# A change to a kernel

A Trainium2 kernel in raw Bass. Each change is traced through the code before it is run; then its result is given, and at the end why.

## The inputs

The reference program's inputs, by name, type and shape:

~~~text
x: float32 [32, 64, 128]
ctx_1024: float32 [32, 1601, 128]
mask_BxS2_bf1: bool [32, 1601]
L0_xattn_self_out_w: float32 [128, 128]
L0_xattn_self_out_b: float32 [128]
L0_xattn_cross_in_w: float32 [384, 128]
L0_xattn_cross_in_b: float32 [384]
L0_xattn_cross_out_w: float32 [128, 128]
L0_xattn_cross_out_b: float32 [128]
L0_xattn_ln1_g: float32 [128]
L0_xattn_ln1_b: float32 [128]
L0_xattn_ln2_g: float32 [128]
L0_xattn_ln2_b: float32 [128]
L0_xattn_ln3_g: float32 [128]
L0_xattn_ln3_b: float32 [128]
L0_xattn_ffn_w1: float32 [512, 128]
L0_xattn_ffn_b1: float32 [512]
L0_xattn_ffn_w2: float32 [128, 512]
L0_xattn_ffn_b2: float32 [128]
L0_attn_Wq: float32 [128, 128]
L0_attn_Wk: float32 [128, 128]
L0_attn_Wv: float32 [128, 128]
L0_attn_Wo: float32 [128, 128]
L0_attn_fmq_w: float32 [16, 16]
L0_attn_fmq_b: float32 [16]
L0_attn_fmk_w: float32 [16, 16]
L0_attn_fmk_b: float32 [16]
L0_attn_rms_w: float32 [16]
L0_ffn_Wr: float32 [128, 8]
L0_ffn_br: float32 [8]
L0_ffn_W1: float32 [8, 128, 192]
L0_ffn_b1: float32 [8, 192]
L0_ffn_W2: float32 [8, 192, 128]
L0_ffn_b2: float32 [8, 128]
L1_xattn_Wq: float32 [1024, 128]
L1_xattn_Wkv: float32 [2048, 128]
L1_xattn_Wout: float32 [128, 1024]
L1_xattn_b_out: float32 [128]
L1_attn_wq: float32 [128, 128]
L1_attn_bq: float32 [128]
L1_attn_wk: float32 [128, 128]
L1_attn_bk: float32 [128]
L1_attn_wv: float32 [128, 128]
L1_attn_bv: float32 [128]
L1_attn_wg: float32 [128, 128]
L1_attn_bg: float32 [128]
L1_attn_wo: float32 [128, 128]
L1_attn_bo: float32 [128]
L1_attn_wd: float32 [16, 128]
L1_attn_bd: float32 [16]
L1_attn_gamma: float32 [128]
L1_attn_beta: float32 [128]
L1_ffn_Wr: float32 [128, 8]
L1_ffn_br: float32 [8]
L1_ffn_W1: float32 [8, 128, 512]
L1_ffn_b1: float32 [8, 512]
L1_ffn_W2: float32 [8, 128, 512]
L1_ffn_b2: float32 [8, 512]
L1_ffn_W3: float32 [8, 512, 128]
L1_ffn_b3: float32 [8, 128]
~~~

## The kernel

This version passes the check below. Parts that the changes do not touch are left out, as marked.

~~~python
from contextlib import ExitStack
import numpy as np
import concourse.bass as bass
from concourse import mybir
P = 128
B, L, D = 32, 64, 128
S = 1601
PAIRS = B // 2
G = 4
GROUPS = PAIRS // G
H = 16
HD = D // H
HP = H // 2
LH = 8
LD = D // LH
XD = 64
# ... lines 17 to 19 left out
E = 8
# ... lines 21 to 23 left out
U1 = E * F1 // P
FT = F2 // P
# ... lines 26 to 32 left out
KL = S - (KT - 1) * P
F32 = mybir.dt.float32
BF16 = mybir.dt.bfloat16
F16 = mybir.dt.float16
U8 = mybir.dt.uint8
# ... lines 38 to 44 stand in the diff
        at[name] = (n, w)
        n += w
    return at, n
W_ITEMS = [("self_out", D), ("c_wq", 4 * P), ("c_wk", P), ("c_wv", D), ("c_out", D), ("ffn1", F0), ("ffn2", F0),
           ("l_wq", D), ("l_wk", D), ("l_wv", D), ("l_wo", D), ("l_fq", D), ("l_fk", D),
           ("r1", E), ("r2", E), ("m1_b1", U1), ("m2_b1", E * FT), ("m2_b2", E * FT),
           ("a_wq", D), ("a_wqT", D), ("a_wk", D), ("a_wkT", D), ("a_wv", D), ("a_wg", D), ("a_wd", H), ("a_wo", D),
           ("c_bq", 4), ("c_bk", 1), ("c_bv", 1), ("ffn_b1", F0 // P), ("l_bq", 1), ("l_bk", 1), ("ln1_gc", 1), ("ln1_bc", 1), ("c_out_bc", 1), ("ln2_gc", 1), ("ln2_bc", 1), ("ffn_b2c", 1), ("a_bq", 1), ("a_bk", 1)]
W_AT, W_N = layout(W_ITEMS)
R_ITEMS = [("self_out_b", D),
           ("ln3_g", D), ("ln3_b", D), ("rms", D), ("x_b", D), ("a_bv", D), ("a_bg", D),
           ("a_bd", H), ("a_bo", D), ("a_g", D), ("a_b", D), ("br1", E), ("br2", E)]
R_AT, R_N = layout(R_ITEMS)
C_ITEMS = [("ident", P), ("head8", H), ("head16", LH), ("stack", L), ("half", 2), ("avg64", P), ("avg512", P),
# ... lines 59 to 112 left out
class Stage:
    pass
def build(nc, A, out, stages=STAGES):
    ctx = ExitStack()
    with ctx:
        c = Shared()
        c.nc, c.A, c.out = nc, A, out
        c.sem = lambda name: ctx.enter_context(nc.semaphore(name))
        sb = lambda name, shape, dt=F32: ctx.enter_context(nc.sbuf_tensor(name, shape, dt))
        c.ps = ctx.enter_context(nc.psum_tensor("banks", [P, 8, 512], F32))
        c.w = sb("weights", [P, W_N])
        c.r = sb("rows", [P, R_N])
# ... lines 125 to 127 left out
        c.xT = sb("xT", [P, PAIRS + 1, D])
        c.o = sb("o", [P, PAIRS, D])
        c.fold = sb("fold", [P, H, D])
        c.foldv = sb("foldv", [P, H, D])
# ... lines 132 to 139 left out
        def W(name, a=0, b=None):
            s, n = W_AT[name]
            return c.w[:, s + a:s + (n if b is None else b)]
        def R(name):
            s, n = R_AT[name]
            return c.r[:, s:s + n]
        def C(name, a=0, b=None):
            s, n = C_AT[name]
            return c.c[:, s + a:s + (n if b is None else b)]
        c.W, c.R, c.C = W, R, C
# ... lines 150 to 156 stand in the diff
            left -= len(segment)
            sems = []
            def new_sem(name):
                sems.append(nc.alloc_semaphore(name=name))
                return sems[-1]
# ... lines 162 to 167 left out
def run_segment(c, parts, last):
    nc = c.nc
    before = []
    for m in parts:
        m.before, before = before, m.after
    with nc.Block() as block:
# ... lines 174 to 182 left out
        def _(sp):
            run("sp", sp)
            if last:
                for s, v in before:
                    sp.wait_ge(s, v)
                sp.dma_start(c.out.rearrange("(i b) l d -> (b l) i d", b=2), c.x[:]).then_inc(c.stored, 16)
                sp.wait_ge(c.stored, 16)
# ... lines 190 to 204 left out
    def f32(self, *shape):
        n = int(np.prod(shape))
        v = self.c.arena[:, self.at:self.at + n]
        self.at += n
        assert self.at <= self.c.ARENA, self.at
        if len(shape) > 1:
            names = "abcdef"[:len(shape)]
            v = v.rearrange(f"p ({' '.join(names)}) -> p {' '.join(names)}", **dict(zip(names[1:], shape[1:])))
        return v
# ... lines 214 to 228 left out
def spread(ap, n, axis=2):
    if axis == 2:
        return ap.unsqueeze(2).to_broadcast([P, ap.shape[1], n])
    return ap.unsqueeze(1).to_broadcast([P, n, ap.shape[1]])
def setup(c):
    A = c.A
    m = Stage()
    constant = c.sem("constants_set")
    def sp(eng):
        eng.dma_start(c.w[:], A["weights"]).then_inc(c.loaded, 16)
        eng.dma_start(c.r[:], A["rows"]).then_inc(c.loaded, 16)
        eng.dma_start(c.c[:], A["consts"]).then_inc(c.loaded, 16)
        eng.dma_start(c.x[:], A["x"].rearrange("(i b) l d -> (b l) i d", b=2)).then_inc(c.loaded, 16)
    def pool(eng):
        eng.memset(c.xT[:, PAIRS, :], 0.0).then_inc(constant, 1)
        eng.memset(c.one[:], 1.0).then_inc(constant, 1)
        eng.memset(c.dec[:], -5.0 * LN2).then_inc(constant, 1)
        eng.memset(c.eps[:], EPS).then_inc(constant, 1)
        eng.memset(c.power[:], -0.5).then_inc(constant, 1)
    m.engines = dict(sp=sp, pool=pool)
    m.after = [(c.loaded, 64), (constant, 5)]
    return m
def settle(c, dve):
    n = c.spared % 64
    dve.memset(c.spare[:, n:n + 1], 0.0)
    c.spared += 1
def wait_if(eng, sem, value):
    if value > 0:
        eng.wait_ge(sem, value)
class Norm:
    def __init__(self, c, k, name, affine=None):
        self.c, self.affine = c, affine
        self.stats = k.f32(G, 6)
        self.mv = k.f32(G, 2)
        self.rstd = k.f32(G, 1)
        self.s_stats, self.s_mv, self.s_rstd = (c.sem(f"{name}_{n}") for n in ("stats", "mean_var", "rstd"))
        self.log = k.f32(G)
        self.s_log = c.sem(f"{name}_log")
        self.ready = c.sem(f"{name}_ready")
        if affine:
            self.s_n, self.s_g = c.sem(f"{name}_normed"), c.sem(f"{name}_scaled")
    def dve(self, eng, g, src, dst, wait=None):
        for j in range(G):
            if wait:
                wait(j)
            eng.bn_stats(self.stats[:, j, :], src(j)).then_inc(self.s_stats, 1)
        for j in range(G):
            eng.wait_ge(self.s_stats, nth(g, j))
            settle(self.c, eng)
            eng.bn_aggr(self.mv[:, j, :], self.stats[:, j, :]).then_inc(self.s_mv, 1)
# ... lines 279 to 284 left out
        if self.affine:
            for j in range(G):
                eng.wait_ge(self.s_n, nth(g, j))
                eng.tensor_tensor(dst(j), dst(j), self.c.R(self.affine[0]), ALU.mult).then_inc(self.s_g, 1)
            for j in range(G):
                eng.wait_ge(self.s_g, nth(g, j))
                eng.tensor_tensor(dst(j), dst(j), self.c.R(self.affine[1]), ALU.add).then_inc(self.ready, 1)
    def act(self, eng, g):
        eng.wait_ge(self.s_mv, g * G + G)
        eng.activation(self.log, self.mv[:, :, 1], ACT.Ln, bias=self.c.eps[:, 0:1]).then_inc(self.s_log, 1)
        eng.wait_ge(self.s_log, g + 1)
        eng.activation(self.rstd[:, :, 0], self.log, ACT.Exp, scale=-0.5).then_inc(self.s_rstd, 1)
class Norms:
    def __init__(self, c, k, name):
        self.c = c
        self.stats, self.mv = k.f32(PAIRS, 6), k.f32(PAIRS, 2)
        self.var, self.rstd = k.f32(PAIRS), k.f32(PAIRS)
        self.s_stats, self.s_mv, self.s_var, self.s_rstd, self.ready = (
# ... lines 303 to 314 stand in the diff
            eng.wait_ge(self.s_mv, g * G + G)
            eng.tensor_tensor(self.var[:, r], self.mv[:, r, 1], self.c.eps[:].to_broadcast([P, G]), ALU.add).then_inc(self.s_var, 1)
            eng.wait_ge(self.s_var, g + 1)
            eng.tensor_tensor(self.rstd[:, r], self.var[:, r], self.c.power[:].to_broadcast([P, G]),
                              ALU.pow).then_inc(self.s_rstd, 1)
    def dve_apply(self, eng, g, src, dst):
        eng.wait_ge(self.s_rstd, g + 1)
        for i in range(g * G, g * G + G):
            eng.tensor_scalar(dst(i), src(i), self.mv[:, i, 0:1], self.rstd[:, i:i + 1], ALU.subtract,
                              ALU.mult).then_inc(self.ready, 1)
class Turn:
    def __init__(self, c, name):
        self.c = c
        self.ps, self.ready = c.sem(f"{name}_psum"), c.sem(f"{name}_ready")
    def pe(self, eng, g, src, bank, made):
        for j in range(G):
            eng.wait_ge(made, nth(g, j))
            eng.transpose(bank(j), src(j), self.c.C("ident")).then_inc(self.ps, 1)
    def act(self, eng, g, bank, dst, **kw):
        for j in range(G):
            eng.wait_ge(self.ps, nth(g, j))
            eng.activation(dst(j), bank(j), ACT.Identity if kw else ACT.Copy, **kw).then_inc(self.ready, 1)
class HeadMix:
    def __init__(self, c, k, name):
        self.c = c
        self.spread = k.f32(G, 2, H * L)
# ... lines 341 to 390 left out
    def act_turn(self, eng, g):
        c = self.c
        for j in range(G):
            eng.wait_ge(self.s_ptps, nth(g, j))
            eng.activation(self.pt[:, j, :].rearrange("p (x n) -> p x n", x=2), c.ps[:, 2 * j:2 * j + 2, :],
                           ACT.Copy).then_inc(self.s_pt, 1)
# ... lines 397 to 409 left out
def self_attention(c):
    m = Stage()
    k = Carver(c)
    N = PAIRS
    scale = D ** -0.5
    xn, on = c.o, c.y
# ... lines 416 to 422 left out
    stats, mv, var, rstd = k.f32(G, 6), k.f32(G, 2), k.f32(G), k.f32(G)
# ... lines 424 to 428 left out
    QUAD = (0, 2, 1, 3)
    LAST = N + 6
    def pe(eng):
        def scores(i, y):
            bank = 2 * (i % 2)
            at = slice(y * 4 * L, (y + 1) * 4 * L)
            if y == 0:
                wait_if(eng, s["marked"], i - 1)
                eng.wait_ge(s["xT"], i // G + 1)
# ... lines 438 to 446 left out
        def turn(i):
            wait_if(eng, s["probs"], i)
            if i == 0:
                eng.wait_ge(s["xT"], GROUPS)
# ... lines 451 to 458 left out
        def mix(i):
# ... lines 460 to 463 left out
            for n in range(HP):
                hp = 2 * QUAD[n // 2] + n % 2
# ... lines 466 to 575 left out
    def pool(eng):
        eng.memset(vals.rearrange("p i b h e d -> p (i b h e d)"), 0.0).then_inc(s["preset"], 1)
        eng.wait_ge(s["preset"], 1)
        for h2 in range(2):
            r = slice(h2 * L, (h2 + 1) * L)
            eng.memset(vals[r, :, :, :, h2, HD:HV].rearrange("p i b h d -> p (i b h) d"), 1.0).then_inc(s["preset"], 1)
        eng.wait_ge(s["preset"], 3)
        norms.pool(eng)
        for g in range(GROUPS):
            eng.wait_ge(s["mean_var"], 4 * g + 4)
            wait_if(eng, s["normed"], 4 * g)
            eng.tensor_tensor(var, mv[:, :, 1], c.eps[:].to_broadcast([P, G]), ALU.add).then_inc(s["var"], 1)
            eng.wait_ge(s["var"], g + 1)
            eng.tensor_tensor(rstd, var, c.power[:].to_broadcast([P, G]), ALU.pow).then_inc(s["rstd"], 1)
    def dve(eng):
# ... lines 591 to 593 left out
        def held(i, h):
# ... lines 595 to 618 left out
        def measure(g):
            eng.wait_ge(s["proj"], g + 1)
            for j in range(G):
                eng.bn_stats(stats[:, j, :], c.ps[:, 7, j * D:(j + 1) * D]).then_inc(s["stats"], 1)
            for j in range(G):
                eng.wait_ge(s["stats"], nth(g, j))
                settle(c, eng)
                eng.bn_aggr(mv[:, j, :], stats[:, j, :]).then_inc(s["mean_var"], 1)
# ... lines 627 to 644 left out
    m.engines = dict(pe=pe, dve=dve, act=act, pool=pool)
    m.after = [(s["yT"], GROUPS)]
    return m
def cross_attention_0(c):
# ... lines 649 to 658 left out
    qf, qt = k.f32(4, L), k.f32(4, L)
# ... lines 660 to 665 left out
    sem = lambda n: c.sem(f"x0_{n}")
# ... lines 667 to 671 left out
    q_ps, q_made, q_high, q_low, q_part, q_spread = (sem(f"q_{n}") for n in ("psum", "made", "high", "low", "part", "spread"))
# ... lines 673 to 677 left out
    o_ps, o_masked, s1_made, f_ps, f_rec, f_out = (sem(f"o_{n}") for n in (
        "psum", "masked", "summed", "final_psum", "recip", "out"))
    chunks = [(0, 512), (512, 1024), (1024, 1536), (1536, S)]
    UNITS = 4
    flat = lambda a: a.rearrange("p s q -> p (s q)")
    def later(i, v, by):
        return i + (v + by) // UNITS, (v + by) % UNITS
    def unit_no(i, v):
        return i * UNITS + v
# ... lines 687 to 689 left out
    def sp(eng):
# ... lines 691 to 721 left out
    def pool(eng):
# ... lines 723 to 731 left out
        def split_queries(i, b):
            n = i * 2 + b + 1
            eng.wait_ge(q_made, n)
            eng.tensor_tensor(flat(qhi), flat(qf), c.one[:].to_broadcast([P, 4 * L]), ALU.mult).then_inc(q_high, 1)
# ... lines 736 to 738 left out
            eng.tensor_tensor(qx, qf, qt, ALU.add).then_inc(q_part, 1)
# ... lines 740 to 754 left out
    def pe(eng):
        held = {}
        def take_bank7(until):
            if held["until"] is not None:
                eng.wait_ge(*held["until"])
            held["until"] = until
        def keys(i, b, n):
            take_bank7((k_copied, i * 8 + 4 * b + n + 1))
# ... lines 763 to 765 left out
            eng.matmul(c.ps[:, 7, 0:z - a], c.W("c_wk"), ctxT[:, b, a:z], start=True, stop=True).then_inc(k_ps, 1)
        def values(i, b, n):
            take_bank7((v_made, i * 8 + 4 * b + n + 1))
            for kt in range(4 * n, min(4 * n + 4, KT)):
                w = P if kt < KT - 1 else KL
                mm = eng.matmul(c.ps[0:w, 7, (kt % 4) * P:(kt % 4 + 1) * P], ctxT[:, b, kt * P:kt * P + w],
                                c.W("c_wv"), start=True, stop=True)
            mm.then_inc(v_ps, 1)
# ... lines 774 to 780 stand in the diff
            take_bank7((q4b_made, unit_no(i, v) + 1))
            eng.wait_ge(l_made, unit_no(i, v) + 1)
            for s2 in range(2):
                o = c.ps[:, 7, s2 * P:(s2 + 1) * P]
# ... lines 785 to 792 stand in the diff
                eng.matmul(c.ps[r, 7, at:at + L], c.C(a), s1, start=True, stop=False)
                mm = eng.matmul(c.ps[r, 7, at:at + L], c.C(b), om[:, 3, :], start=False, stop=True)
            mm.then_inc(f_ps, 1)
        def maxima(i, v, a):
            b, sh = v // 2, v % 2
            n = unit_no(i, v)
# ... lines 799 to 801 left out
            for rt in range(2):
                wait_if(eng, a_max, n * 14 + 2 * a + rt - 1)
                h = slice(rt * L, rt * L + L)
# ... lines 805 to 813 left out
        def scores(i, v, st):
            b, sh = v // 2, v % 2
            at = 7 * v + st
            if st == 0:
                eng.wait_ge(q4b_made, unit_no(i, v) + 1)
# ... lines 819 to 830 left out
        def mix(i, v, st):
# ... lines 832 to 834 left out
            if st == 0:
                wait_if(eng, o_masked, unit_no(i, v))
# ... lines 837 to 858 left out
        for a in range(STEPS):
            maxima(0, 0, a)
        queries(0, 1)
        shifts(0, 0)
        maxima(0, 1, 0)
        maxima(0, 1, 1)
        scores(0, 0, 0)
        scores(0, 0, 1)
        def body(i, more):
# ... lines 868 to 896 stand in the diff
        pairs(eng, body)
        final(PAIRS - 1, UNITS - 1)
    def dve(eng):
# ... lines 900 to 906 stand in the diff
            for rt in range(2):
                eng.wait_ge(a_ps, n * 14 + 2 * a + rt + 1)
                if a < 6:
                    o = mxp[:, v % 2, a // 3, rt, a % 3:a % 3 + 1]
                    s = c.ps[:, rt, :]
                else:
                    o = mxp[:, v % 2, :, rt, 3]
                    s = c.ps[:, rt, 0:2 * KL].rearrange("p (s n) -> p s n", n=KL)
                eng.tensor_reduce(o, s, AX, ALU.max).then_inc(a_max, 1)
        def spread_max(i, v):
            n = unit_no(i, v)
# ... lines 918 to 939 left out
        def final(i, v):
            n = unit_no(i, v)
            b, r = v // 2, slice(v % 2 * L, v % 2 * L + L)
            eng.wait_ge(f_ps, n + 1)
            eng.reciprocal(rd[r, :], c.ps[r, 7, L:2 * L]).then_inc(f_rec, 1)
            eng.wait_ge(f_rec, n + 1)
            eng.tensor_tensor(c.o[r, i, b * L:(b + 1) * L], c.ps[r, 7, 0:L], rd[r, :], ALU.mult).then_inc(f_out, 1)
        eng.tensor_copy(unit, c.C("ident")).then_inc(unit_made, 1)
# ... lines 948 to 955 left out
        queries(0, 1)
        add_shift(0, 0)
        maxima(0, 1, 0)
        maxima(0, 1, 1)
        def body(i, more):
            for v in range(UNITS):
                here = lambda by: more or v + by < UNITS
                old = i + v > 0
                for st in range(STEPS):
                    if st == 0 and old:
                        mask_mix(*later(i, v, -1))
                    if st < 5:
                        if here(1):
# ... lines 969 to 982 stand in the diff
    def act(eng):
        def keys(i, b, n):
            a, z = chunks[n]
            eng.wait_ge(k_ps, i * 8 + 4 * b + n + 1)
            wait_if(eng, k_split, i * 8 + 4 * b + n - 3)
            eng.activation(kf[:, a:z], c.ps[:, 7, 0:z - a], ACT.Identity, bias=c.W("c_bk")).then_inc(k_copied, 1)
        def values(i, b, n):
# ... lines 990 to 995 left out
            eng.activation(o, s, ACT.Copy).then_inc(v_made, 1)
        def exps(i, v, st):
# ... lines 998 to 1000 left out
            w, n = (P, 512) if st < STEPS - 1 else (KL, 256)
# ... lines 1002 to 1007 left out
        for n in range(4):
            keys(0, 1, n)
        def body(i, more):
            for v in range(UNITS):
# ... lines 1012 to 1019 stand in the diff
                        elif more:
                            keys(i + 1, v // 2, n)
        pairs(eng, body)
    m.engines = dict(sp=sp, pool=pool, pe=pe, dve=dve, act=act)
    m.after = [(f_out, PAIRS * UNITS)]
    return m
def rows(buf):
    return lambda j: buf[:, j, :]
def feed_forward(c):
    m = Stage()
    k = Carver(c)
# ... lines 1031 to 1034 left out
    stats, mv, var, rstd = k.f32(2, G, 6), k.f32(2, G, 2), k.f32(2, G), k.f32(2, G)
# ... lines 1036 to 1041 left out
    def pe(eng):
# ... lines 1043 to 1051 left out
        def turn(g):
# ... lines 1053 to 1085 left out
    def act(eng):
        def inputs(g):
            wait_if(eng, s["proj"], g - 1)
            eng.activation(oT[:, g % 2, :], grp(c.o, g), ACT.Identity, bias=c.W("c_bv")).then_inc(s["o_copied"], 1)
            eng.activation(xb[:, g % 2, :], grp(c.xT, g), ACT.Identity, bias=c.W("c_out_bc")).then_inc(s["xb"], 1)
        inputs(0)
        inputs(1)
        for g in range(GROUPS):
# ... lines 1094 to 1099 left out
            eng.activation(x2b[:, g % 2, :], x2T[:, g % 2, :], ACT.Identity, bias=c.W("ffn_b2c")).then_inc(s["x2b"], 1)
# ... lines 1101 to 1107 left out
    def pool(eng):
        def deviation(g, n, mv, var, rstd):
            eng.wait_ge(s["mean_var" + n], 4 * g + 4)
            eng.tensor_tensor(var[:, g % 2, :], mv[:, g % 2, :, 1], c.eps[:].to_broadcast([P, G]), ALU.add)\
               .then_inc(s["var" + n], 1)
            eng.wait_ge(s["var" + n], g + 1)
            eng.tensor_tensor(rstd[:, g % 2, :], var[:, g % 2, :], c.power[:].to_broadcast([P, G]), ALU.pow)\
               .then_inc(s["rstd" + n], 1)
        for g in range(GROUPS + 2):
            if g < GROUPS:
                deviation(g, "2", mv, var, rstd)
            if g >= 2:
                deviation(g - 2, "3", mv3, var3, rstd3)
    def dve(eng):
        def measure(g, bank, n, stats, mv):
            for j in range(G):
                eng.bn_stats(stats[:, g % 2, j, :], c.ps[:, bank, j * D:(j + 1) * D]).then_inc(s["stats" + n], 1)
            for j in range(G):
                eng.wait_ge(s["stats" + n], nth(g, j))
                settle(c, eng)
                eng.bn_aggr(mv[:, g % 2, j, :], stats[:, g % 2, j, :]).then_inc(s["mean_var" + n], 1)
# ... lines 1129 to 1156 left out
    m.engines = dict(pe=pe, dve=dve, act=act, pool=pool)
    m.after = [(s["x_ready"], GROUPS)]
    return m
def linear_attention(c):
    m = Stage()
    k = Carver(c)
    N = PAIRS
    xn, on = c.y, c.o
# ... lines 1165 to 1249 left out
    def act(eng):
        eng.wait_ge(s["fold_psum"], 1)
        eng.activation(wq, c.ps[:, 0, 0:D], ACT.Copy).then_inc(s["folded"], 1)
        eng.activation(wk, c.ps[:, 0, D:2 * D], ACT.Copy).then_inc(s["folded"], 1)
        eng.activation(nbk, c.W("l_bk"), ACT.Copy, scale=-1.0).then_inc(s["folded"], 1)
        for g in range(GROUPS):
            eng.wait_ge(s["turned"], g + 1)
            eng.activation(grp(c.xT, g), c.ps[:, 4 + g, :], ACT.Copy).then_inc(s["xT"], 1)
        eng.wait_ge(s["offsets"], 2)
        eng.wait_ge(s["folded"], 3)
# ... lines 1260 to 1270 left out
        eng.activation(lg, ss, ACT.Ln, scale=1.0 / LD, bias=c.eps[:, 0:1]).then_inc(s["logs"], 1)
        eng.wait_ge(s["logs"], 1)
        eng.activation(rr, lg, ACT.Exp, scale=-0.5).then_inc(s["rstd"], 1)
        for g in range(GROUPS):
            eng.wait_ge(s["oT_psum"], g + 1)
            eng.activation(oT[:, g, :], c.ps[:, g, :], ACT.Copy).then_inc(s["oT"], 1)
    def pool(eng):
        norms.pool(eng)
# ... lines 1279 to 1320 left out
    m.engines = dict(pe=pe, dve=dve, act=act, pool=pool)
    m.after = [(s["x_ready"], GROUPS)]
    return m
def mixture(c, layer):
# ... lines 1325 to 1327 left out
    N = PAIRS
    if layer == 1:
        w1, w2, w3 = k.f32(E * F1), None, k.f32(2 * E * D)
        units, bias, router, row = U1, "m1_b1", "r1", "br1"
        need = lambda e: [(3 * e // 2, 2 * e), (3 * e // 2 + 1, 2 * e + 1)]
    else:
        w1, w2, w3 = k.f32(E * F2), k.f32(E * F2), k.f32(E * FT * D)
        units, bias, router, row = E * FT, "m2_b1", "r2", "br2"
        need = lambda e: [(e * FT + f, e * FT + f) for f in range(FT)]
    bo = k.f32(G * D)
    xn = k.f32(N, D)
    stats, mv, var, rstd = k.f32(N, 6), k.f32(N, 2), k.f32(N), k.f32(N)
    lg, ex, sm, rs = k.f32(N, E), k.f32(N, E), k.f32(N), k.f32(N)
    NS = 6
    pr, rest, m8 = k.f32(N, E + NS), k.f32(N, E + NS), k.f32(N, 8)
    comb, combT = k.f32(N, E), k.f32(P)
    NH = 4
    hT = k.f32(NH, G * P)
    gate = k.f32(2, G * P) if layer == 2 else None
    names = ["w_loaded", "sentinels", "stats", "mean_var", "var", "rstd", "normed", "turned_psum", "xT", "logits", "biased",
# ... lines 1348 to 1353 stand in the diff
    def sp(eng):
# ... lines 1355 to 1360 stand in the diff
            for j in range(G):
                i = g * G + j
                eng.wait_ge(s["normed"], i + 1)
                mm = eng.transpose(c.ps[:, g, j * P:(j + 1) * P], xn[:, i, :], c.C("ident"))
            mm.then_inc(s["turned_psum"], 1)
        for g in range(GROUPS):
            eng.wait_ge(s["xT"], g + 1)
            for j in range(G):
                i = g * G + j
                mm = eng.matmul(c.ps[:, 6, i * E:(i + 1) * E], c.xT[:, i, :], c.W(router), start=True, stop=True)
        mm.then_inc(s["logits"], 1)
        eng.wait_ge(s["w_loaded"], 16 * nw)
        def hidden(g, u):
# ... lines 1374 to 1376 left out
            if layer == 1:
                eng.matmul(c.ps[:, n % 2, :], w1[:, w], xT(g), start=True, stop=True).then_inc(s["hidden_psum"], 1)
            else:
                bk = 2 * (n % 2)
                eng.matmul(c.ps[:, bk, :], w1[:, w], xT(g), start=True, stop=True)
                eng.matmul(c.ps[:, bk + 1, :], w2[:, w], xT(g), start=True, stop=True).then_inc(s["hidden_psum"], 1)
        def results(g, e):
            n = g * E + e
            wait_if(eng, s["out_added"], n - 1)
            eng.wait_ge(s["hidden"], g * units + need(e)[-1][0] + 1)
            for j in range(G):
                for x, (u, wo) in enumerate(need(e)):
                    mm = eng.matmul(c.ps[:, 4 + e % 2, j * P:(j + 1) * P], hT[:, (g * units + u) % NH, j * P:(j + 1) * P],
                                    w3[:, wo * D:(wo + 1) * D], start=x == 0, stop=x == len(need(e)) - 1)
            mm.then_inc(s["out_psum"], 1)
        def biases(g):
            if g == 0:
                eng.wait_ge(s["comb"], 1)
                eng.transpose(c.ps[:, 7, 0:P], comb.rearrange("p i e -> p (i e)"), c.C("ident")).then_inc(s["combT_psum"], 1)
                eng.wait_ge(s["combT"], 1)
            else:
# ... lines 1398 to 1403 stand in the diff
                while ahead < GROUPS * units and ahead <= g * units + need(e)[-1][0] + 1:
                    hidden(ahead // units, ahead % units)
                    ahead += 1
# ... lines 1407 to 1412 stand in the diff
            eng.wait_ge(s["out_psum"], v // units * E + last_use[v % units] + 1)
    def act(eng):
        for g in range(GROUPS):
            eng.wait_ge(s["turned_psum"], g + 1)
            eng.activation(xT(g), c.ps[:, g, :], ACT.Copy).then_inc(s["xT"], 1)
        eng.wait_ge(s["shifted"], 1)
        eng.activation(ex.rearrange("p i e -> p (i e)"), lg.rearrange("p i e -> p (i e)"), ACT.Exp).then_inc(s["exps"], 1)
# ... lines 1420 to 1427 stand in the diff
            if layer == 1:
                free_hidden(eng, n)
                eng.activation(hT[:, n % NH, :], c.ps[:, n % 2, :], ACT.Gelu, bias=c.W(bias, u, u + 1)).then_inc(s["hidden"], 1)
            else:
# ... lines 1432 to 1442 stand in the diff
            eng.bn_stats(stats[:, i, :], c.x[:, i, :]).then_inc(s["stats"], 1)
        for i in range(N):
            eng.wait_ge(s["stats"], i + 1)
            settle(c, eng)
            eng.bn_aggr(mv[:, i, :], stats[:, i, :]).then_inc(s["mean_var"], 1)
        eng.wait_ge(s["rstd"], 1)
        for i in range(N):
            eng.tensor_scalar(xn[:, i, :], c.x[:, i, :], mv[:, i, 0:1], rstd[:, i:i + 1], ALU.subtract,
                              ALU.mult).then_inc(s["normed"], 1)
        eng.wait_ge(s["logits"], 1)
        eng.tensor_tensor(lg, c.ps[:, 6, 0:N * E].rearrange("p (i e) -> p i e", e=E),
                          c.R(row).unsqueeze(1).to_broadcast([P, N, E]), ALU.add).then_inc(s["biased"], 1)
        eng.wait_ge(s["biased"], 1)
        if layer == 2:
            eng.tensor_copy(pr[:, :, 0:E], lg).then_inc(s["probs"], 1)
        eng.tensor_reduce(sm, lg, AX, ALU.max).then_inc(s["max"], 1)
        eng.wait_ge(s["max"], 1)
        eng.tensor_tensor(lg, lg, spread(sm, E), ALU.subtract).then_inc(s["shifted"], 1)
        eng.wait_ge(s["exps"], 1)
        if layer == 1:
# ... lines 1463 to 1466 left out
            eng.tensor_tensor(pr[:, :, 0:E], ex, spread(sm, E), ALU.mult).then_inc(s["probs"], 1)
# ... lines 1468 to 1482 left out
        else:
# ... lines 1484 to 1490 left out
            eng.tensor_tensor(comb, ex, spread(sm, E), ALU.mult).then_inc(s["comb"], 1)
        eng.wait_ge(s["comb"], 1)
        def results(g, e):
            n = g * E + e
            eng.wait_ge(s["out_psum"], n + 1)
            wait_if(eng, s["out_added"], n)
            if e == 2:
                eng.wait_ge(s["bias_added"], g + 1)
# ... lines 1499 to 1502 left out
                                                in1=x, op0=ALU.mult, op1=ALU.add)
            last.then_inc(s["out_added"], 1)
            if e == 1:
                eng.wait_ge(s["bias_psum"], g + 1)
# ... lines 1507 to 1512 stand in the diff
                    for f in range(FT):
                        n = g * units + e * FT + f
                        if f == 2 and n > 2:
                            results((n - FT) // units, e - 1 if e else E - 1)
                        eng.wait_ge(s["gate"], n + 1)
                        free_hidden(eng, n)
                        eng.scalar_tensor_tensor(out=hT[:, n % NH, :], in0=c.ps[:, 2 * (n % 2) + 1, :],
                                                 scalar=c.W("m2_b2", n % units, n % units + 1), in1=gate[:, n % 2, :],
# ... lines 1521 to 1574 stand in the diff
    T = HP
    TILES = B * T
    TOP = 2048.0
    k = Carver(c)
    ctxT = k.f32(S)
    ch, cl = k.bf16(2, S + 1), k.bf16(2, S + 1)
    qf = c.y[:].rearrange("p (b i) d -> p b (i d)", b=2)
# ... lines 1582 to 1596 left out
    sem = lambda n: c.sem(f"x1_{n}")
# ... lines 1598 to 1601 left out
    peaked, floored, inverse, units, diag_made = (sem(n) for n in ("ctx_peak", "peak_floored", "peak_inverse", "ctx_unit",
# ... lines 1603 to 1608 left out
    t_ps, t_high, t_low = sem("turned_psum"), sem("turned_high"), sem("turned_low")
    mixed, u_made = sem("mixed_pair"), sem("mix_copied")
    bias_ready, y_ps, recips, y_added = sem("bias_ready"), sem("y_psum"), sem("recips"), sem("y_added")
    f_ps, out_made = sem("out_psum"), sem("out_made")
# ... lines 1613 to 1618 left out
    def sp(eng):
        n = (KT - 1) * P
        eng.wait_ge(padded, 1)
        for bt in range(B):
            b = bt % 2
            if bt > 0:
                eng.wait_ge(ctx_split, bt)
                eng.wait_ge(peaked, bt)
            eng.dma_start(ctxT, c.A["ctxT"][bt]).then_inc(ctxT_loaded, 16)
            wait_if(eng, hidden, bt - 1)
            eng.dma_start(mrow8[:, b, 0:S], c.A["mask"][bt:bt + 1, :].to_broadcast([P, S])).then_inc(mask_loaded[b], 16)
            wait_if(eng, n_split, bt)
            eng.dma_start(ctxn[:, 0:KT - 1, :], c.A["ctx"][bt, 0:n, :].rearrange("(t p) d -> p t d", p=P)).then_inc(ctx_loaded, 16)
            eng.dma_start(ctxn[0:KL, KT - 1, :], c.A["ctx"][bt, n:S, :]).then_inc(ctx_loaded, 16)
    def pool(eng):
# ... lines 1634 to 1636 left out
        for bt in range(B):
# ... lines 1638 to 1647 left out
            eng.tensor_tensor(qh[:, b, :], qf[:, b, :], one(H * L), ALU.mult).then_inc(q_high, 1)
            eng.wait_ge(q_high, bt + 1)
            eng.tensor_tensor(ql[:, b, :], qf[:, b, :], qh[:, b, :], ALU.subtract).then_inc(q_split, 1)
            eng.wait_ge(ctx_loaded, bt * 32 + 32)
            eng.wait_ge(row_made, bt + 1)
            eng.tensor_tensor(ctxn, ctxn, spread(row, KT, axis=1), ALU.mult).then_inc(n_scaled, 1)
# ... lines 1654 to 1658 left out
    def pe(eng):
        small = {"until": None}
        def take_bank6(until):
            if small["until"] is not None:
                eng.wait_ge(*small["until"])
            small["until"] = until
        def scores(g, half):
            b, hp = g // T % 2, g % T
# ... lines 1667 to 1678 left out
        def turn(g, gr):
# ... lines 1680 to 1702 left out
        def queries(i, x):
            take_bank6((q_made, i * 4 + x + 1))
            for h in range(4):
                mm = eng.matmul(c.ps[:, 6, h * P:(h + 1) * P], c.fold[:, 4 * x + h, :], c.xT[:, i, :], start=True, stop=True)
            mm.then_inc(q_ps, 1)
# ... lines 1708 to 1720 left out
        def final(bt):
            b = bt % 2
            take_bank6((out_made, bt + 1))
            mm = eng.matmul(c.ps[b * L:(b + 1) * L, 6, 0:D], c.C("stack"), acc[:, b, :], start=True, stop=True)
            mm.then_inc(f_ps, 1)
# ... lines 1726 to 1732 left out
        for g in range(TILES + LATE):
            bt, hp = g // T, g % T
# ... lines 1735 to 1764 left out
    def dve(eng):
# ... lines 1766 to 1770 left out
        def maxima(g, half):
            a, z = halves[half]
            eng.wait_ge(scored[half], g + 1)
            if half == 0:
                wait_if(eng, t_ps, 4 * (g - 3))
                if g % T == 0:
                    eng.wait_ge(hidden, g // T + 1)
            src = c.ps[:, 2 * half:2 * half + 2, :].rearrange("p x n -> p (x n)")[:, 0:z - a]
            settle(c, eng)
            eng.tensor_tensor_reduce(out=sm[:, g % 4, a:z], in0=src, in1=hide[:, g // T % 2, a:z], scale=1.0,
                                     scalar=-BIG, op0=ALU.add, op1=ALU.max,
                                     accum_out=mx[:, g % 4, half:half + 1]).then_inc(taken[half], 1)
            if half == 1:
                eng.wait_ge(taken[0], g + 1)
                eng.wait_ge(taken[1], g + 1)
                eng.tensor_scalar(nmx[:, g % 4, :], mx[:, g % 4, 0:1], mx[:, g % 4, 1:2], -scale, ALU.max,
                                  ALU.mult).then_inc(shift, 1)
# ... lines 1788 to 1799 left out
            eng.tensor_scalar(diag, c.C("ident"), per_peak, TOP, ALU.mult, ALU.mult).then_inc(diag_made, 1)
        def project(t):
            bt, hp = t // T, t % T
# ... lines 1803 to 1817 left out
        def final(bt):
            b = bt % 2
            x = c.x[b * L:(b + 1) * L, bt // 2, :]
            eng.wait_ge(f_ps, bt + 1)
            eng.tensor_tensor(x, c.ps[b * L:(b + 1) * L, 6, 0:D], x, ALU.add).then_inc(out_made, 1)
# ... lines 1823 to 1827 left out
        for g in range(TILES + LATE):
            bt, hp = g // T, g % T
# ... lines 1830 to 1847 left out
    def act(eng):
# ... lines 1849 to 1852 left out
        def exp(g):
            b, hp = g // T % 2, g % T
# ... lines 1855 to 1864 left out
        def queries(i, x):
            eng.wait_ge(q_ps, i * 4 + x + 1)
            wait_if(eng, q_split, i * 2)
            o = qf.rearrange("p b (h q) -> p h b q", q=L)[:, 4 * x:4 * x + 4]
            eng.activation(o, c.ps[:, 6, :].rearrange("p (h b q) -> p h b q", b=2, q=L), ACT.Copy).then_inc(q_made, 1)
# ... lines 1870 to 1878 left out
        for g in range(TILES + LATE):
            bt, hp = g // T, g % T
# ... lines 1881 to 1894 left out
    m.engines = dict(sp=sp, pool=pool, pe=pe, dve=dve, act=act)
    m.after = [(out_made, B)]
    return m
def rotary_attention(c):
    m = Stage()
    k = Carver(c)
    N = PAIRS
    xn, qT, gate, on = c.fold, c.foldv, c.y, c.o
# ... lines 1903 to 1924 left out
    QUAD = (0, 2, 1, 3)
# ... lines 1926 to 1928 left out
    def pe(eng):
# ... lines 1930 to 2001 left out
        def turn(i):
# ... lines 2003 to 2010 left out
        def mix(i):
# ... lines 2012 to 2015 left out
            for n in range(HP):
                hp = 2 * QUAD[n // 2] + n % 2
# ... lines 2018 to 2103 left out
        eng.activation(flat, flat, ACT.Identity, bias=c.one[:, 0:1]).then_inc(s["decay_e1"], 1)
# ... lines 2105 to 2107 left out
        eng.activation(flat, flat, ACT.Exp, scale=-8.0 * LN2, bias=c.dec[:, 0:1]).then_inc(s["decay_x"], 1)
        eng.wait_ge(s["decay_x"], 1)
        eng.activation(flat, flat, ACT.Ln, scale=-1.0, bias=c.one[:, 0:1]).then_inc(s["decay"], 1)
# ... lines 2111 to 2137 left out
    def pool(eng):
        eng.memset(vals.rearrange("p i b h e d -> p (i b h e d)"), 0.0).then_inc(s["preset"], 1)
        eng.wait_ge(s["preset"], 1)
        for h2 in range(2):
            r = slice(h2 * L, (h2 + 1) * L)
            eng.memset(vals[r, :, :, :, h2, HD:HV].rearrange("p i b h d -> p (i b h) d"), 1.0).then_inc(s["preset"], 1)
        eng.wait_ge(s["preset"], 3)
        norms.pool(eng)
        def distances(i):
            eng.wait_ge(s["decay"], 1)
            wait_if(eng, s["scores"], i - 1)
            for x in range(2):
                eng.tensor_tensor(heads(dd[:, i % 2, x * 512:(x + 1) * 512], LH), spread(c.C("dist"), LH, 1),
                                  spread(dk[:, i, x * LH:(x + 1) * LH], L), ALU.mult).then_inc(s["dist"], 1)
        for i in range(N):
            distances(i)
# ... lines 2154 to 2237 left out
    m.engines = dict(pe=pe, dve=dve, act=act, pool=pool)
    m.after = [(s["x_ready"], GROUPS)]
    return m
def mixture_1(c):
    return mixture(c, 2)
_INS = ["x", "ctxT", "ctx", "mask", "weights", "rows", "consts", "m1w1", "m1w2", "m1bo", "m2w1", "m2w2", "m2w3", "m2bo", "xw"]
def kernel(**inputs):
# ... lines 2245 to 2284 left out
    w = dict(self_out=v["L0_xattn_self_out_w"].T, c_wq=wq, c_wk=ciw[D + kq].T, c_wv=ciw[2 * D:].T,
# ... lines 2286 to 2293 left out
             c_bq=bq, c_bk=col(cib[D + kq]), c_bv=col(cib[2 * D:]), ffn_b1=rows_of(v["L0_xattn_ffn_b1"].reshape(-1, 1)),
# ... lines 2295 to 2304 left out
    a = dict(
# ... lines 2306 to 2308 left out
        rows=_np.broadcast_to(_np.concatenate([row(v[r[n]], width) for n, width in R_ITEMS])[None], (P, R_N)),
# ... lines 2310 to 2314 left out
        xw=_np.concatenate([rows_of(t) for t in (v["L1_xattn_Wq"], v["L1_xattn_Wkv"][:H * XD], v["L1_xattn_Wkv"][H * XD:],
# ... lines 2316 to 2327 left out
~~~

## The check

Each version is built for the chip and then run in the instruction-level simulator with its race detector on. The run must end, and the outputs must be finite and agree with the reference within bounds. A version can fail by a data race, a semaphore race, a deadlock, NaN or inf, wrong values, a read of memory that it has not written, or a refusal by the build. The simulator fills memory that was never written with NaN and refuses most reads of bytes that still belong to an earlier tile.

## Change 1, to the kernel above

~~~diff
--- before.py
+++ after.py
@@ -38,7 +38,7 @@
 ALU = mybir.AluOpType
 ACT = mybir.ActivationFunctionType
 AX = mybir.AxisListType.X
-STAGES = 9
+STAGES = 8
 def layout(items):
     at, n = {}, 0
     for name, w in items:
@@ -150,7 +150,7 @@
         c.loaded = ctx.enter_context(nc.semaphore("inputs_loaded"))
         c.stored = ctx.enter_context(nc.semaphore("output_stored"))
         segments = [[setup, self_attention, cross_attention_0, feed_forward, linear_attention],
-                    [mixture_0, queries_1], [cross_attention_1], [rotary_attention, mixture_1]]
+                    [mixture_0], [cross_attention_1], [rotary_attention, mixture_1]]
         left = stages + 1
         for n, segment in enumerate(segments):
             segment = segment[:left]
@@ -303,12 +303,14 @@
             c.sem(f"{name}_{n}") for n in ("stats", "mean_var", "var", "rstd", "normed"))
     def dve_stats(self, eng, src):
         for g in range(GROUPS):
-            for i in range(g * G, g * G + G):
-                eng.bn_stats(self.stats[:, i, :], src(i)).then_inc(self.s_stats, 1)
-            for i in range(g * G, g * G + G):
-                eng.wait_ge(self.s_stats, i + 1)
-                settle(self.c, eng)
-                eng.bn_aggr(self.mv[:, i, :], self.stats[:, i, :]).then_inc(self.s_mv, 1)
+            self.dve_measure(eng, g, src)
+    def dve_measure(self, eng, g, src):
+        for i in range(g * G, g * G + G):
+            eng.bn_stats(self.stats[:, i, :], src(i)).then_inc(self.s_stats, 1)
+        for i in range(g * G, g * G + G):
+            eng.wait_ge(self.s_stats, i + 1)
+            settle(self.c, eng)
+            eng.bn_aggr(self.mv[:, i, :], self.stats[:, i, :]).then_inc(self.s_mv, 1)
     def pool(self, eng):
         for g in range(GROUPS):
             r = slice(g * G, g * G + G)
@@ -774,7 +776,7 @@
         def queries(i, b):
             take_bank7((q_made, i * 2 + b + 1))
             for s in range(4):
-                mm = eng.matmul(c.ps[:, 7, s * L:(s + 1) * L], c.W("c_wq", s * P, (s + 1) * P),
+                mm = eng.matmul(c.ps[:, 7, 2 * P + s * L:2 * P + (s + 1) * L], c.W("c_wq", s * P, (s + 1) * P),
                                 c.xT[:, i, b * L:(b + 1) * L], start=True, stop=True)
             mm.then_inc(q_ps, 1)
         def shifts(i, v):
@@ -785,8 +787,11 @@
                 eng.matmul(o, lt[:, s2, :], unit, start=True, stop=False)
                 mm = eng.matmul(o, unit, q4a[:, v // 2, 2 * (v % 2) + s2, :], start=False, stop=True)
             mm.then_inc(m_ps, 1)
-        def final(i, v):
-            take_bank7((f_out, unit_no(i, v) + 1))
+        def final(i, v, alone=True):
+            if alone:
+                take_bank7((f_out, unit_no(i, v) + 1))
+            else:
+                held["until"] = (f_out, unit_no(i, v) + 1)
             eng.wait_ge(s1_made, unit_no(i, v) + 1)
             r = slice(v % 2 * L, v % 2 * L + L)
             for at, a, b in ((0, "num_a", "num_b"), (L, "den_a", "den_b")):
@@ -868,29 +873,32 @@
             for v in range(UNITS):
                 b = v // 2
                 here = lambda by: more or v + by < UNITS
+                asks = v % 2 == 1 and more
                 for st in range(STEPS):
                     if st < 5:
                         if here(1):
                             maxima(*later(i, v, 1), st + 2)
-                    elif here(2):
-                        maxima(*later(i, v, 2), st - 5)
-                    if st < 4:
-                        n = st
+                    elif st == 5 and here(2):
+                        maxima(*later(i, v, 2), 0)
+                    if st == 2:
+                        if asks:
+                            queries(i + 1, v // 2)
+                        if i + v > 0:
+                            final(*later(i, v, -1), alone=not asks)
+                    elif st < 5:
+                        n = st - (st > 2)
                         if v % 2 == 0:
                             if here(2):
                                 values(*((i, 1) if v == 0 else (i + 1, 0)), n)
                         elif more:
                             keys(i + 1, v // 2, n)
-                    elif st == 4:
-                        if i + v > 0:
-                            final(*later(i, v, -1))
-                    elif st == 6 and v % 2 == 1 and more:
-                        queries(i + 1, v // 2)
                     mix(i, v, st)
                     if st < 5:
                         scores(i, v, st + 2)
                     if st == 5 and here(1):
                         shifts(*later(i, v, 1))
+                    if st == 6 and here(2):
+                        maxima(*later(i, v, 2), 1)
                 if here(1):
                     scores(*later(i, v, 1), 0)
                     scores(*later(i, v, 1), 1)
@@ -900,7 +908,7 @@
         def queries(i, b):
             eng.wait_ge(q_ps, i * 2 + b + 1)
             wait_if(eng, q_spread, i * 4 + 2 * b)
-            eng.tensor_tensor(qf, c.ps[:, 7, 0:4 * L].rearrange("p (s q) -> p s q", q=L), spread(c.W("c_bq"), L),
+            eng.tensor_tensor(qf, c.ps[:, 7, 2 * P:2 * P + 4 * L].rearrange("p (s q) -> p s q", q=L), spread(c.W("c_bq"), L),
                               ALU.add).then_inc(q_made, 1)
         def maxima(i, v, a):
             n = unit_no(i, v)
@@ -969,14 +977,14 @@
                             maxima(*later(i, v, 1), st + 2)
                     elif here(2):
                         maxima(*later(i, v, 2), st - 5)
+                    if st == 2 and v % 2 == 1 and more:
+                        queries(i + 1, v // 2)
+                    if st == 2 and old:
+                        final(*later(i, v, -1))
                     if st == 4 and here(1):
                         spread_max(*later(i, v, 1))
-                    if st == 4 and old:
-                        final(*later(i, v, -1))
                     if st == 5 and here(1):
                         add_shift(*later(i, v, 1))
-                    if st == 6 and v % 2 == 1 and more:
-                        queries(i + 1, v // 2)
         pairs(eng, body)
         mask_mix(PAIRS - 1, UNITS - 1)
         final(PAIRS - 1, UNITS - 1)
@@ -1012,8 +1020,8 @@
                 here = lambda by: more or v + by < UNITS
                 for st in range(STEPS):
                     exps(i, v, st)
-                    if 1 <= st < 5:
-                        n = st - 1
+                    if st in (1, 2, 4, 5):
+                        n = st - 1 - (st > 3)
                         if v % 2 == 0:
                             if here(2):
                                 values(*((i, 1) if v == 0 else (i + 1, 0)), n)
@@ -1348,6 +1356,10 @@
              "max", "shifted", "exps", "sums", "recips", "probs", "top8", "marked", "chosen", "comb", "combT_psum", "combT",
              "bias_psum", "bias_added", "hidden_psum", "gate", "hidden", "out_psum", "out_added"]
     s = {n: c.sem(f"{nm}_{n}") for n in names}
+    if layer == 1:
+        xw = k.f32(4, HP * D)
+        q_norms = Norms(c, k, "q1")
+        q = {n: c.sem(f"q1_{n}") for n in ("w_loaded", "fold_psum", "folded", "turned_psum", "xT")}
     A = c.A
     last_use = {u: e for e in range(E) for u, _ in need(e)}
     xT = lambda g: c.xT[:, g * G:(g + 1) * G, :].rearrange("p i d -> p (i d)")
@@ -1355,6 +1367,8 @@
         for w, name in (((w1, "m1w1"), (w3, "m1w2"), (bo, "m1bo")) if layer == 1 else
                         ((w1, "m2w1"), (w2, "m2w2"), (w3, "m2w3"), (bo, "m2bo"))):
             eng.dma_start(w, A[name]).then_inc(s["w_loaded"], 16)
+        if layer == 1:
+            eng.dma_start(xw.rearrange("p a n -> p (a n)"), A["xw"]).then_inc(q["w_loaded"], 16)
     nw = 3 if layer == 1 else 4
     def pe(eng):
         for g in range(GROUPS):
@@ -1398,6 +1412,26 @@
                 eng.wait_ge(s["bias_added"], g)
             r = slice(g * G * E, (g + 1) * G * E)
             eng.matmul(c.ps[:, 6, :], combT[r, :], bo[r, :], start=True, stop=True).then_inc(s["bias_psum"], 1)
+        def fold(f):
+            a, t = f // 4, f % 4
+            if f == 0:
+                eng.wait_ge(q["w_loaded"], 16)
+            wait_if(eng, q["folded"], f)
+            for x in range(2):
+                hp = 2 * t + x
+                for h2 in range(2):
+                    r = slice(h2 * XD, (h2 + 1) * XD)
+                    mm = eng.matmul(c.ps[:, 2 + h2, x * D:(x + 1) * D], xw[r, 2 * a, hp * D:(hp + 1) * D],
+                                    xw[r, 2 * a + 1, hp * D:(hp + 1) * D], start=True, stop=True)
+            mm.then_inc(q["fold_psum"], 1)
+        def turn_queries(g):
+            eng.wait_ge(q["folded"], 8)
+            wait_if(eng, q["xT"], g - 1)
+            for j in range(G):
+                i = g * G + j
+                eng.wait_ge(q_norms.ready, i + 1)
+                mm = eng.transpose(c.ps[:, 2 + g % 2, j * P:(j + 1) * P], xn[:, i, :], c.C("ident"))
+            mm.then_inc(q["turned_psum"], 1)
         ahead = 0
         for g in range(GROUPS):
             for e in range(E):
@@ -1407,6 +1441,12 @@
                 results(g, e)
                 if e == 1:
                     biases(g)
+                if layer == 1 and g == 0:
+                    fold(e)
+                if layer == 1 and g > 0 and e == 6:
+                    turn_queries(g - 1)
+        if layer == 1:
+            turn_queries(GROUPS - 1)
     def free_hidden(eng, n):
         v = n - NH
         if v >= 0:
@@ -1420,8 +1460,22 @@
         def weights():
             eng.wait_ge(s["combT_psum"], 1)
             eng.activation(combT, c.ps[:, 7, 0:P], ACT.Copy).then_inc(s["combT"], 1)
+        def fold(f):
+            dst = (c.fold, c.foldv)[f // 4]
+            t = f % 4
+            eng.wait_ge(q["fold_psum"], f + 1)
+            eng.activation(dst[:, 4 * t:4 * t + 4, :].rearrange("p (x h) d -> p h x d", h=2),
+                           c.ps[:, 2:4, 0:2 * D].rearrange("p h (x d) -> p h x d", x=2), ACT.Copy).then_inc(q["folded"], 1)
+        def turn_queries(g):
+            eng.wait_ge(q["turned_psum"], g + 1)
+            eng.activation(xT(g), c.ps[:, 2 + g % 2, :], ACT.Copy).then_inc(q["xT"], 1)
+        folds = {(need(e)[-1][0] + 3): e for e in range(E)}
         for n in range(GROUPS * units):
             u = n % units
+            if layer == 1 and n in folds:
+                fold(folds[n])
+            if layer == 1 and n >= units and n % units == units - 1 and n // units > 0:
+                turn_queries(n // units - 1)
             if n == need(1)[-1][0] + 2:
                 weights()
             eng.wait_ge(s["hidden_psum"], n + 1)
@@ -1432,11 +1486,15 @@
                 wait_if(eng, s["hidden"], n - 1)
                 eng.activation(gate[:, n % 2, :], c.ps[:, 2 * (n % 2), :], ACT.Silu,
                                bias=c.W(bias, u, u + 1)).then_inc(s["gate"], 1)
+        if layer == 1:
+            turn_queries(GROUPS - 1)
     def pool(eng):
         eng.wait_ge(s["mean_var"], N)
         eng.tensor_tensor(var, mv[:, :, 1], c.eps[:].to_broadcast([P, N]), ALU.add).then_inc(s["var"], 1)
         eng.wait_ge(s["var"], 1)
         eng.tensor_tensor(rstd, var, c.power[:].to_broadcast([P, N]), ALU.pow).then_inc(s["rstd"], 1)
+        if layer == 1:
+            q_norms.pool(eng)
     def dve(eng):
         eng.memset(pr[:, :, E:E + NS], BIG).then_inc(s["sentinels"], 1)
         for i in range(N):
@@ -1507,6 +1565,9 @@
                 eng.wait_ge(s["out_added"], n + 1)
                 x = c.x[:, g * G:(g + 1) * G, :].rearrange("p i d -> p (i d)")
                 eng.tensor_tensor(x, c.ps[:, 6, :], x, ALU.add).then_inc(s["bias_added"], 1)
+        def measure(g):
+            eng.wait_ge(s["out_added"], g * E + E)
+            q_norms.dve_measure(eng, g, lambda i: c.x[:, i, :])
         for g in range(GROUPS):
             for e in range(E):
                 if layer == 2:
@@ -1521,54 +1582,21 @@
                                                  op0=ALU.add, op1=ALU.mult).then_inc(s["hidden"], 1)
                 else:
                     results(g, e)
+                    if g > 0 and e == 2:
+                        measure(g - 1)
+                    if g > 0 and e == 5:
+                        eng.wait_ge(s["turned_psum"], GROUPS)
+                        q_norms.dve_apply(eng, g - 1, lambda i: c.x[:, i, :], lambda i: xn[:, i, :])
+        if layer == 1:
+            measure(GROUPS - 1)
+            q_norms.dve_apply(eng, GROUPS - 1, lambda i: c.x[:, i, :], lambda i: xn[:, i, :])
         if layer == 2:
             results(GROUPS - 1, E - 1)
     m.engines = dict(sp=sp, pe=pe, dve=dve, act=act, pool=pool)
-    m.after = [(s["out_added"], GROUPS * E), (s["bias_added"], GROUPS)]
+    m.after = [(s["out_added"], GROUPS * E), (s["bias_added"], GROUPS)] + ([(q["xT"], GROUPS)] if layer == 1 else [])
     return m
 def mixture_0(c):
     return mixture(c, 1)
-def queries_1(c):
-    m = Stage()
-    k = Carver(c)
-    w = k.f32(4, HP * D)
-    xn = k.f32(G, D)
-    pre, turn = Norm(c, k, "q1_pre"), Turn(c, "q1_xT")
-    s = {n: c.sem(f"q1_{n}") for n in ("w_loaded", "fold_psum", "folded")}
-    def sp(eng):
-        eng.dma_start(w.rearrange("p a n -> p (a n)"), c.A["xw"]).then_inc(s["w_loaded"], 16)
-    def pe(eng):
-        eng.wait_ge(s["w_loaded"], 16)
-        for a in range(2):
-            if a == 1:
-                eng.wait_ge(s["folded"], 4)
-            for q in range(4):
-                for h2 in range(2):
-                    r = slice(h2 * XD, (h2 + 1) * XD)
-                    for x in range(2):
-                        hp = 2 * q + x
-                        mm = eng.matmul(c.ps[:, 2 * q + h2, x * D:(x + 1) * D], w[r, 2 * a, hp * D:(hp + 1) * D],
-                                        w[r, 2 * a + 1, hp * D:(hp + 1) * D], start=True, stop=True)
-                mm.then_inc(s["fold_psum"], 1)
-        eng.wait_ge(s["folded"], 8)
-        for g in range(GROUPS):
-            turn.pe(eng, g, rows(xn), lambda j: c.ps[:, 2 * j, 0:P], pre.ready)
-    def act(eng):
-        for a, dst in ((0, c.fold), (1, c.foldv)):
-            for q in range(4):
-                eng.wait_ge(s["fold_psum"], 4 * a + q + 1)
-                eng.activation(dst[:, 4 * q:4 * q + 4, :].rearrange("p (x h) d -> p h x d", h=2),
-                               c.ps[:, 2 * q:2 * q + 2, 0:2 * D].rearrange("p h (x d) -> p h x d", x=2),
-                               ACT.Copy).then_inc(s["folded"], 1)
-        for g in range(GROUPS):
-            pre.act(eng, g)
-            turn.act(eng, g, lambda j: c.ps[:, 2 * j, 0:P], lambda j: c.xT[:, g * G + j, :])
-    def dve(eng):
-        for g in range(GROUPS):
-            pre.dve(eng, g, lambda j: c.x[:, g * G + j, :], rows(xn), wait=lambda j: wait_if(eng, turn.ready, g * G))
-    m.engines = dict(sp=sp, pe=pe, dve=dve, act=act)
-    m.after = [(turn.ready, PAIRS), (s["folded"], 8)]
-    return m
 def cross_attention_1(c):
     m = Stage()
     scale = XD ** -0.5
~~~

### Trace

1. Hunks in order.
 - STAGES goes from 9 to 8, and `queries_1` leaves segment 2.
 - `Norms.dve_stats` is split so that `dve_measure(eng, g, src)` carries one group.
 - cross_attention_0, PE: `queries` writes bank 7 columns 256:512 instead of 0:256. `final` gains `alone`. In the body, `queries` and `final` move to st 2, keys/values run at st 0, 1, 3, 4, and `maxima(later 2, 1)` moves behind `mix(…, 6)`.
 - cross_attention_0, DVE: `queries` reads columns 256:512, and `queries` and `final` move to st 2. ACT: keys/values run at st 1, 2, 4, 5.
 - mixture, layer 1: adds `xw`, `q_norms` and five `q` semaphores, a DMA of "xw", PE `fold`/`turn_queries` on banks 2 and 3, their ACT partners writing `c.fold`, `c.foldv` and `c.xT`, a Pool norm pass, and DVE measure/apply. `m.after` gains `q["xT"]`.
 - The old `queries_1` is deleted.

2. Stage count. The segments hold 5 + 1 + 1 + 2 = 9 stages and `left = stages + 1` is 9. The last stage still runs.

3. Keys/values in cross_attention_0. On PE, `n = st - (st > 2)` gives 0, 1, 2, 3 at st 0, 1, 3, 4. On ACT, `st - 1 - (st > 3)` gives 0, 1, 2, 3 at st 1, 2, 4, 5. Can they block each other? PE at st 2 waits for chunk 1, which ACT makes after `exps(2)`, whose scores PE issued at st 0. PE at st 4 waits for chunk 2, after `exps(4)`, whose scores came at st 2. `shifts` at st 5 waits for chunk 3, after `exps(5)`, scores issued at st 3. The first unit (i+v = 0) has no final and no asks. No cycle shows.

4. DVE order at st 2: maxima 4 of the next unit, then `queries(i+1, v//2)`, then `final(previous)`. PE issues the same three in the same order. DVE `queries` also waits on `q_spread`; the Pool lines that raise it are left out. PE's maxima a=0 at st 5 and a=1 at st 6 match DVE's st 5 and 6.

5. Bank 7 when `asks` holds, first at i=0, v=1, st 2. PE runs `take_bank7((q_made, 3))`, which waits for the former user, then four matmuls into `c.ps[:, 7, 256:512]` ending in `q_ps`. Next is `final(0, 0, alone=False)`. That path only assigns `held["until"] = (f_out, 1)`; it does not wait for `q_made`. Its one visible wait is `eng.wait_ge(s1_made, 1)`. It then writes `c.ps[r, 7, 0:128]` on partitions 0-63.

6. Meanwhile DVE passes `eng.wait_ge(q_ps, 3)` and reads `c.ps[:, 7, 2 * P:2 * P + 4 * L]` on all 128 partitions. The columns are disjoint (0:128 against 256:512), but bank and quadrants 0 and 1 are the same. The Trainium skill's PSUM page says a TensorE write with a VectorE read in one bank × quadrant raises PSUM_COLLISION even at disjoint columns, and that the guard must be by bank, not by address.

7. Does `s1_made` order them by another road? It belongs to the mix sum of the previous unit, which DVE starts with `mask_mix(*later(i, v, -1))` at st 0, before DVE's `queries` at st 2. The body of `mask_mix` and the Pool lines are left out, but the printed value is that of the previous unit (1 at i=0, v=1), while the read in question belongs to the new query. On the printed lines nothing makes `s1_made` follow `q_made`. If it is already raised, the final matmuls go out directly behind the query matmuls, just as DVE starts its read.

8. Is the reverse direction safe? The next bank 7 user waits for `f_out`. DVE issues queries before final, and that final needs `f_ps`. This protects later writers, not the final matmuls themselves. In the old code `final` always took the bank and waited for its last reader, so the removed wait is exactly the one at issue. The start flag is harmless: query groups are already stopped, so cleared bits alter no data.

9. Mixture fold. `need(e)[-1][0]` is 1, 2, 4, 5, 7, 8, 10, 11, so the ACT folds sit at n = 4, 5, 7, 8, 10, 11, 13, 14, all distinct. PE issues fold(0) after results(0,0), which needs hidden 2. PE fold(1) waits for folded 1, made before n=4, while hidden(3) was already issued. Fold(7) waits for folded 7, from n=13; hidden(12) was issued in the e=7 look-ahead. This closes. Banks 2 and 3 were read out before logits through `s["xT"]`. Row tile 0-63 writes only bank 2 and row tile 64-127 only bank 3, so tiles do not meet in a bank.

10. `turn_queries`. PE issues turn_queries(0) after results(1,6), needing hidden 23; ACT has done n=22 before its wait at n=23. The xT(0) overwrite follows `hidden_psum` ≥ 23, past all 12 hidden matmuls that read group 0. DVE overwrites `xn` after `turned_psum` ≥ 4. Banks alternate, guarded by `wait_if(q["xT"], g - 1)`, and the first use by folded 8. The last group drains on all three engines.

11. `measure(g-1)` waits for `out_added` = 8g, and results at e=2 already waited for `bias_added`, so c.x is final. Pool's rstd covers mv for the apply. The q names "stats, mean_var, var, rstd, normed" and "w_loaded, fold_psum, folded, turned_psum, xT" do not collide.

12. Space. `xw` adds 4096 floats and `q_norms` 160. Layer 1 weights are 1536 + 2048, against at least 9216 for layer 2, whose `f == 2` branch implies FT ≥ 3, in the same arena. The growth stays under layer 2.

13. Weighing. The mixture part closes. The remaining fault is the PE write of bank 7 in `final(alone=False)` beside DVE's query read of the same bank, with no wait on `q_made`. It recurs at every odd unit with a next pair. The doubt is the hidden summing code and how strictly banks are compared. The forecast is a data race in the form of a PSUM bank conflict, in cross_attention_0.

Verdict before the run: it fails with a data race (chance of passing: 36 in 100).

### Result

The version failed with a data race.

~~~text
PsumBankConflict: PSUM bank conflict (core 0): DVE READ(banks) and the earlier PE WRITE(banks) both use PSUM bank 7, partitions 0-31, and nothing orders them: the earlier instruction is PE instruction #974 and engine DVE is only synchronized with PE instructions through #970.
Prior Instruction I-2291 :  PE Matmult out=[dt.float32@banks_set+3648:[[4096, 64], [1, 64]]] in=[dt.float32@arena_set+22677:[[33000, 128], [1, 64]], dt.float32@consts_set+942:[[1908, 128], [1, 64]]] start_tensor_calc=False stop_tensor_calc=True tile_size=(128, 64) tile_position=(0, 0)  update:S[x0_o_final_psum]++1
Current Instruction I-15242 : DVE TensorTensor wait:S[x0_q_spread]>=4 out=[dt.float32@arena_set+20717:[[33000, 128], [1, 256]]] in=[dt.float32@banks_set+3840:[[4096, 128], [1, 256]], dt.float32@weights_set+3820:[[3840, 128], [1, 4], [0, 64]]] op=AluOpType.add  update:S[x0_q_made]++1
~~~

## Trying a fix

Steps 5 to 7 found it: #970 is the last query matmul, #974 the last of four in `final(0, 0, alone=False)`, at 3648 = 7*512 + 64, against the read from 3840; `q_spread` >= 4 is `queries(1, 0)`. `final` must wait for `q_made` before writing bank 7, which `take_bank7` supplies.

~~~diff
--- before.py
+++ after.py
@@ -788,9 +788,6 @@
                 mm = eng.matmul(o, unit, q4a[:, v // 2, 2 * (v % 2) + s2, :], start=False, stop=True)
             mm.then_inc(m_ps, 1)
-        def final(i, v, alone=True):
-            if alone:
-                take_bank7((f_out, unit_no(i, v) + 1))
-            else:
-                held["until"] = (f_out, unit_no(i, v) + 1)
+        def final(i, v):
+            take_bank7((f_out, unit_no(i, v) + 1))
             eng.wait_ge(s1_made, unit_no(i, v) + 1)
             r = slice(v % 2 * L, v % 2 * L + L)
@@ -885,5 +882,5 @@
                             queries(i + 1, v // 2)
                         if i + v > 0:
-                            final(*later(i, v, -1), alone=not asks)
+                            final(*later(i, v, -1))
                     elif st < 5:
                         n = st - (st > 2)
~~~

Every `final` that follows `queries` now waits for `q_made`, so its writes come after the DVE read. DVE issues `queries` before `final`, and both engines have already passed the same maxima, so the printed lines show no cycle. The risk is `q_spread`, raised by left-out Pool lines that might need a later PE step. PE already waited through `f_out` one step later, which makes that unlikely. A fault in the mixture part could still show. Chance of passing: 79 in 100.

The patched version passed the check.

The run confirms that the wait on `q_made` closes the reported conflict and that the left-out Pool lines cause no deadlock; the patched version was not run on a chip. It cures the fault. It gives up one part of the change, the hold that `queries` and `final` shared. The columns 256:512 stay, though the wait now separates the two groups without them. The mixture part passed along with the rest, not tested alone.

## Why change 1 failed

The rule goes by bank and quadrant, in the message and in the Trainium skill's PSUM page. On that page such an overlap raises PSUM_COLLISION and spoils reads, so a run on a chip can give wrong values (not run). Before the change `final` always called `take_bank7` at st 4, and `queries` came at st 6, so each writer of the bank waited for its former reader.

The trace in hindsight. The cause was reached, and steps 5 to 7 decided it. The recount agrees with the trace: `q_made` 3, `folds` at 4, 5, 7, 8, 10, 11, 13, 14, and 160 floats for `q_norms`.

Step 7 rested on the left-out body of `mask_mix`. The message settles that doubt, since nothing ordered the two accesses, so `s1_made` gives no order. The doubt in step 13 about how strictly banks are compared is settled too. The trace named no second fault, and the patched version keeps the mixture part that steps 9 to 12 closed.

To carry over. When two PE groups are let into the same quadrant of one PSUM bank under a single hold, check that the second group's matmuls are ordered against each reader of the first, by a wait on one side or the other. Disjoint columns do not separate a PE write from a DVE read in the same bank and quadrant.
